# A change to a kernel

A Trainium2 kernel in raw Bass. Each change is traced through the code before it is run; then its result is given, and at the end why.

## The inputs

From the reference program:

~~~python
kernel_name = 'mk_xattn_seq_d1_seqx_r4_e9e1e8'
~~~

The reference program's inputs, by name, type and shape:

~~~text
x: float32 [4, 1024, 256]
ctx_1024: float32 [4, 77, 256]
L0_xattn_Wq: float32 [256, 256]
L0_xattn_Wkv: float32 [512, 256]
L0_xattn_Wo: float32 [256, 256]
L0_xattn_bo: float32 [256]
L0_xattn_ln_q_g: float32 [256]
L0_xattn_ln_q_b: float32 [256]
L0_xattn_ln_kv_g: float32 [256]
L0_xattn_ln_kv_b: float32 [256]
L0_xattn_W1: float32 [1024, 256]
L0_xattn_b1: float32 [1024]
L0_xattn_W2: float32 [256, 1024]
L0_xattn_b2: float32 [256]
~~~

## The kernel

This version passes the check below. Parts that the changes do not touch are left out, as marked.

~~~python
from contextlib import ExitStack
import concourse.bass as bass
from concourse import mybir
F32 = mybir.dt.float32
F32R = mybir.dt.float32r
ALU = mybir.AluOpType
ACT = mybir.ActivationFunctionType
AX = mybir.AxisListType
P = 128
B, NQ, NK, D = 4, 1024, 77, 256
H = 16
HD = D // H
DFF = 4 * D
C = 512
QT = C // P
KT = D // P
FT = DFF // P
NC = B * NQ // C
CPB = NQ // C
HPT = P // HD
NP = H // 2
QPT = P // 32
# ... lines 23 to 25 left out
EPS = 1e-5
GQ, BQ, GKV, BKV, B1 = 0, KT, 2 * KT, 3 * KT, 4 * KT
NPAR = 4 * KT + FT
# ... lines 29 to 32 left out
def first(c):
    return isinstance(c[0], int) and c == (0, 0)
def upto(c, n, k=0):
    i, u = c
    return i * (2 * n) + (n * u + k)
def build(nc, x, ctx_in, wqT, wkvT, woT, w1T, w2T, params, bo_d, b2_d, out):
    x_d = x.rearrange("b (h q p) d -> (b h) p q d", q=QT, p=P)
    out_d = out.rearrange("b (h q p) d -> (b h) p q d", q=QT, p=P)
    es = ExitStack()
    with es:
        def sb(name, shape, dt=F32):
            return es.enter_context(nc.sbuf_tensor(name, shape, dt))
        def sem(name):
            return es.enter_context(nc.semaphore(name))
        wq = [sb(f"wq_{s}", [P, KT, D], F32R) for s in ("hi", "lo")]
        wo = [sb(f"wo_{s}", [P, KT, D], F32R) for s in ("hi", "lo")]
        w1 = [sb(f"w1_{s}", [P, KT, DFF], F32R) for s in ("hi", "lo")]
        w2 = [sb(f"w2_{s}", [P, FT, D], F32R) for s in ("hi", "lo")]
        par = sb("par", [P, NPAR])
        q_bias = sb("q_bias", [P, KT])
        bo_row = sb("bo_row", [P, D])
        b2_row = sb("b2_row", [P, D])
        ident = sb("ident", [P, P])
        head_mask = sb("head_mask", [P, HPT])
        pick = sb("pick", [H, H, NK])
        neg_half = sb("neg_half", [P, QT])
        eps = sb("eps", [P, QT])
        k_split = [sb(f"k_{s}", [P, KT, B * NK], F32R) for s in ("hi", "lo")]
        k_diag = [sb(f"k_diag_{s}", [P, KT, HPT, NK], F32R) for s in ("hi", "lo")]
        k_stack = sb("k_stack", [KROWS, H, NK], F32R)
        v_all = sb("v_all", [NK, B, D])
        v_ones = sb("v_ones", [NK, H, 2, HD])
        xs = [sb(f"x_{u}", [P, QT, D]) for u in range(2)]
        stats = sb("stats", [P, QT, 6])
# ... lines 67 to 72 stand in the diff
        q_stack = sb("q_stack", [KROWS, NP, C], F32R)
        neg_max = sb("neg_max", [P, QT, H])
        neg_max_t = sb("neg_max_t", [H, C], F32R)
        probs = sb("probs", [P, PTR, 2, C])
        o_raw = sb("o_raw", [P, QT, C])
        rsum = sb("rsum", [P, QT, H])
        o_nat = xn
        x2 = [sb(f"x2_{u}", [P, QT, D]) for u in range(2)]
        x2t = [sb(f"x2t_{s}", [P, KT, C], F32R) for s in ("hi", "lo")]
        h_full = sb("h_full", [P, FT, C])
        h = [sb(f"h_{s}", [P, FT, C], F32R) for s in ("hi", "lo")]
        q_stack_v = q_stack[:, :, :].rearrange("p (t g) n -> p t g n", t=KT)
        k_stack_v = k_stack[:, :, :].rearrange("p (t g e) k -> p t g (e k)", t=KT, e=2)
        k_diag_v = [kd[:, :, :, :].rearrange("p t (g e) k -> p t g (e k)", e=2) for kd in k_diag]
        w1_raw = h_full[:, 0:4, :].rearrange("p f n -> p (f n)").rearrange("p (k n) -> p k n", k=KT)
        w2_raw = h_full[:, 4:8, :].rearrange("p f n -> p (f n)").rearrange("p (f n) -> p f n", f=FT)
        pv_flat = probs[:, :, :, :].rearrange("p a b n -> p (a b n)")
        wkv_raw = pv_flat[:, 0:1024].rearrange("p (k n) -> p k n", k=KT)
        wq_raw = pv_flat[:, 1024:1536].rearrange("p (k n) -> p k n", k=KT)
        wo_raw = pv_flat[:, 1536:2048].rearrange("p (k n) -> p k n", k=KT)
        or_flat = o_raw[:, :, :].rearrange("p a n -> p (a n)")
        ctx = or_flat[0:NK, 0:B * D].rearrange("p (b n) -> p b n", b=B)
        ctx_t = or_flat[:, B * D:B * D + KT * B * NK].rearrange("p (k n) -> p k n", k=KT)
        ps = es.enter_context(nc.psum_tensor("ps", [P, 8, 512], F32))
# ... lines 97 to 102 stand in the diff
            ident_zeroed ident_ready mask_set mask_low mask_ready pick_zeroed pick_ready pick_loaded half_set
            v_set ctx_stats ctx_mv ctx_var ctx_rstd ctx_normed ctx_ps ctx_t_ready
            kd_ps kd_hi_ready kd_lo_ready vd_ps v_ready qb_ps qb_ready wq_hi_ready wq_lo_ready
            wo_hi_ready wo_lo_ready w1_hi_ready w1_lo_ready w2_hi_ready w2_lo_ready
            k_diag_ready k_stack_loaded v_ones_ready
            stats_ready mv_ready var_ready rstd_ready xn_ready xbo_ready
            xt_ps xt_hi_ready xt_lo_ready q_ps q_hi_ready q_lo_ready q_stack_loaded
            s_ps max_ready mt_ps mt_ready st_ps exp_ready pv_ps o_raw_ready
            ot_ps rsum_ready o_nat_ready at_ps o_hi_ready o_lo_ready op_ps x2_ready
            x2t_ps x2_hi_ready x2_lo_ready x2b_ready h_ps h_full_ready h_hi_ready h_lo_ready
            y_ps y_ready""".split()
        S = {n: sem(n) for n in names}
        x_loaded = [sem(f"x_loaded_{u}") for u in range(2)]
        out_stored = [sem(f"out_stored_{u}") for u in range(2)]
        block = es.enter_context(nc.Block())
        FIRST = (0, 0)
        Q_DMAS, K_DMAS = 3 * QPT + 1, 3 * QPT
# ... lines 120 to 125 stand in the diff
                down = step(c, -2) if p is None or p >= 2 else None
                nxt = step(c, 1) if p is None or p + 1 < NC else None
# ... lines 128 to 134 stand in the diff
                for u in range(2):
                    phase((i, u))
            for p in range(6, NC + 2):
                phase((p // 2, p % 2), p)
        @block.sync
        def _(sp):
# ... lines 141 to 149 stand in the diff
                if down is not None:
                    i, u = down
                    sp.wait_ge(S["y_ready"], upto(down, 2, 2))
                    sp.dma_start(out_d[i * 2 + u], x2[u][:]).then_inc(out_stored[u], 16)
            def part2(tail, front, up, new_batch):
                if front is None:
                    return
                if tail is not None:
                    sp.wait_ge(S["st_ps"], upto(tail, NP, NP))
                if new_batch:
                    sp.wait_ge(S["k_diag_ready"], front[0] * 4 + 4)
                    for r, s in enumerate((0, 0, 1)):
                        for g in range(QPT):
                            sp.dma_start(f32(k_stack_v[32 * r:32 * r + 32, :, g, :]),
                                         f32(k_diag_v[s][32 * g:32 * g + 32, :, g, :])
                                         ).then_inc(S["k_stack_loaded"], 16)
                for r, s, ready in ((0, 0, "q_hi_ready"), (2, 0, "q_hi_ready"), (1, 1, "q_lo_ready")):
                    sp.wait_ge(S[ready], upto(front, KT, KT))
                    for g in range(QPT):
                        sp.dma_start(f32(q_stack_v[32 * r:32 * r + 32, :, g, :]), f32(qt[s][32 * g:32 * g + 32, :, :])
                                     ).then_inc(S["q_stack_loaded"], 16)
                sp.wait_ge(S["mt_ready"], upto(front, 1, 1))
                sp.dma_start(f32(q_stack[96:KROWS, :, :]),
                             f32(neg_max_t[:]).unsqueeze(1).broadcast_to([H, NP, C])
                             ).then_inc(S["q_stack_loaded"], 16)
                i, u = step(front, 1)
# ... lines 176 to 181 stand in the diff
        @block.gpsimd
        def _(pool):
            pool.memset(ident[:], 0.0).then_inc(S["ident_zeroed"], 1)
            pool.memset(head_mask[:], 1.0).then_inc(S["mask_set"], 1)
            pool.memset(pick[:], 0.0).then_inc(S["pick_zeroed"], 1)
            pool.memset(neg_half[:], -0.5).then_inc(S["half_set"], 1)
            pool.memset(eps[:], EPS).then_inc(S["half_set"], 1)
            pool.memset(v_ones[:], 1.0).then_inc(S["v_set"], 1)
# ... lines 190 to 193 left out
            pool.affine_select(out=head_mask[:], in_=head_mask[:], compare_op=ALU.is_ge, fill=0.0, base=0,
                               pattern=[[-HD, HPT]], channel_multiplier=1).then_inc(S["mask_low"], 1)
            pool.wait_ge(S["mask_low"], 1)
            pool.affine_select(out=head_mask[:], in_=head_mask[:], compare_op=ALU.is_ge, fill=0.0,
                               base=HD - 1, pattern=[[HD, HPT]], channel_multiplier=-1
                               ).then_inc(S["mask_ready"], 1)
            pool.wait_ge(S["pick_zeroed"], 1)
            pool.affine_select(out=pick[:], in_=pick[:], compare_op=ALU.not_equal, fill=1.0, base=0,
# ... lines 202 to 216 stand in the diff
                                   ALU.add).then_inc(S["xbo_ready"], 1)
# ... lines 218 to 232 stand in the diff
                    pool.wait_ge(S["x2t_ps"], upto(tail, KT, KT))
                    pool.tensor_tensor(x2[u][:], x2[u][:], b2_row[:].unsqueeze(1).broadcast_to([P, QT, D]),
                                       ALU.add).then_inc(S["x2b_ready"], 1)
# ... lines 236 to 253 stand in the diff
                if first(core):
                    act.wait_ge(S["wq_lo_ready"], KT)
                    act.wait_ge(S["wo_lo_ready"], 1)
                for g in range(NP):
                    act.wait_ge(S["st_ps"], upto(core, NP, g + 1))
                    if g >= PTR:
# ... lines 260 to 265 stand in the diff
                        return
                    for f in fs:
                        if f == 0:
                            if first(up):
                                act.wait_ge(S["w1_lo_ready"], 1)
                                act.wait_ge(S["w2_lo_ready"], 1)
                            else:
                                act.wait_ge(S["h_lo_ready"], upto(step(up, -1), FT // 2, FT // 2))
# ... lines 274 to 303 stand in the diff
                        act.wait_ge(S["at_ps"], upto(tail, KT, k + 1))
                        act.activation(xt[0][:, k, :], BANK[AB[k]], ACT.Copy).then_inc(S["o_hi_ready"], 1)
                silu(3, 4, 5, 6, 7)
                if tail is not None:
                    for k in range(KT):
                        act.wait_ge(S["x2t_ps"], upto(tail, KT, k + 1))
                        act.activation(x2t[0][:, k, :], BANK[AB[k]], ACT.Copy).then_inc(S["x2_hi_ready"], 1)
            phases(act, part1, part2)
        @block.vector
        def _(dve):
            dve.wait_ge(S["ctx_loaded"], 16)
            for b in range(B):
# ... lines 316 to 326 stand in the diff
                for q in range(QT):
                    dve.bn_stats(stats[:, q, :], xs[u][:, q, :]).then_inc(S["stats_ready"], 1)
                dve.wait_ge(S["stats_ready"], upto(c, QT, QT))
            def mean_var(c):
                for q in range(QT):
                    dve.bn_aggr(mv[:, q, :], stats[:, q, :]).then_inc(S["mv_ready"], 1)
            def normalise(c):
                _, u = c
                dve.wait_ge(S["rstd_ready"], upto(c, 1, 1))
# ... lines 336 to 356 stand in the diff
                                  ).then_inc(S["wq_hi_ready"], 1)
            for k in range(KT):
                dve.wait_ge(S["wq_hi_ready"], k + 1)
# ... lines 360 to 369 stand in the diff
                t = slice(2 * g, 2 * g + 2)
# ... lines 371 to 373 left out
                dve.tensor_tensor(h[1][:, t, :], h_full[:, t, :], f32(h[0][:, t, :]), ALU.subtract
                                  ).then_inc(S["h_lo_ready"], 1)
            def save_o(c, *js):
                if c is not None:
                    for j in js:
                        dve.wait_ge(S["pv_ps"], upto(c, QT, j + 1))
                        dve.tensor_copy(o_raw[:, j, :], BANK[AB[j % 2]]).then_inc(S["o_raw_ready"], 1)
            def part1(core, down, nxt):
                if nxt is not None:
                    stats_of(nxt)
                if down is not None:
# ... lines 385 to 394 stand in the diff
                    for s in range(2):
                        dve.wait_ge(S["y_ps"], upto(down, 2, s + 1))
                        y = x2[u][:, 2 * s:2 * s + 2, :]
# ... lines 398 to 424 stand in the diff
                        o_v = BANK[AB[q % 2]].rearrange("p (h e d) -> p h e d", h=H, e=2)
                        dve.reciprocal(rsum[:, q, :], o_v[:, :, 1, 0]).then_inc(S["rsum_ready"], 1)
                        dve.wait_ge(S["rsum_ready"], upto(tail, QT, q + 1))
                        dve.tensor_tensor(o_nat[:, q, :].rearrange("p (h d) -> p h d", h=H), o_v[:, :, 0, :],
                                          rsum[:, q, :].unsqueeze(2).broadcast_to([P, H, HD]), ALU.mult
                                          ).then_inc(S["o_nat_ready"], 1)
# ... lines 431 to 448 stand in the diff
                    i, u = tail
                    if not (isinstance(i, int) and i == 0):
                        dve.wait_ge(out_stored[u], i * 16)
                    dve.wait_ge(S["xbo_ready"], upto(tail, 1, 1))
                    for s in range(2):
                        dve.wait_ge(S["op_ps"], upto(tail, 2, s + 1))
                        q = slice(2 * s, 2 * s + 2)
# ... lines 456 to 466 stand in the diff
                    for k in range(KT):
                        dve.wait_ge(S["x2_hi_ready"], upto(tail, KT, k + 1))
                        dve.tensor_tensor(x2t[1][:, k, :], BANK[AB[k]], f32(x2t[0][:, k, :]), ALU.subtract
                                          ).then_inc(S["x2_lo_ready"], 1)
            phases(dve, part1, part2)
        @block.tensor
        def _(pe):
            def turn(dst, src, n=P):
                return pe.transpose(dst, src, ident[0:n, 0:n])
            pe.wait_ge(S["ident_ready"], 1)
            for k in range(KT):
                for b in range(B):
# ... lines 479 to 505 stand in the diff
                if j == 0 and not first(core):
                    pe.wait_ge(S["x2_lo_ready"], upto(step(core, -1), KT, KT))
                if j >= 2:
                    pe.wait_ge(S["o_raw_ready"], upto(core, QT, j - 1))
                pe.wait_ge(S["exp_ready"], upto(core, NP, 2 * j + 2))
                for n in range(4):
                    last = pe.matmul(BANK[AB[j % 2]][32 * n:32 * n + 32, :],
                                     v_ones[:, 4 * j + n, :, :].rearrange("k e d -> k (e d)"),
                                     probs[0:NK, (2 * j + n // 2) % PTR, n % 2, :], start=True, stop=True,
                                     tile_position=(0, 32 * n))
                last.then_inc(S["pv_ps"], 1)
            def part1(core, down, nxt):
                def down_tile(f):
# ... lines 519 to 526 left out
                    for s in range(2):
                        for q in range(2):
                            for n, (a, w) in enumerate(SPLITS):
                                last = pe.matmul(BANK[CD[s]][:, q * D:(q + 1) * D],
# ... lines 531 to 533 left out
                        if f == FT - 1:
                            last.then_inc(S["y_ps"], 1)
                down_tile(0)
                down_tile(1)
                for g in range(NP):
                    if core is not None:
                        if g == 0:
                            pe.wait_ge(S["q_stack_loaded"], upto(core, Q_DMAS * 16, Q_DMAS * 16))
                            if first(core):
                                pe.wait_ge(S["pick_loaded"], 16)
                            if core[1] == 0:
                                pe.wait_ge(S["k_stack_loaded"], core[0] * (K_DMAS * 16) + K_DMAS * 16)
                        if g >= 2:
                            pe.wait_ge(S["exp_ready"], upto(core, NP, g - 1))
                        for e in range(2):
# ... lines 549 to 554 stand in the diff
                        values(core, (g - 3) // 2)
            def part2(tail, front, up, new_batch):
                def up_tiles(*fs):
                    if up is None:
                        return
                    for f in fs:
                        if f == 0:
                            pe.wait_ge(S["x2_lo_ready"], upto(up, KT, KT))
# ... lines 563 to 569 stand in the diff
                        for n, (w, a) in enumerate(SPLITS):
                            for k in range(KT):
                                last = pe.matmul(BANK[CD[f % 2]], w1[w][:, k, f * P:(f + 1) * P], x2t[a][:, k, :],
                                                 start=(n == 0 and k == 0), stop=(n == 2 and k == KT - 1))
                        last.then_inc(S["h_ps"], 1)
                def turn_o(*qs):
                    if tail is None:
                        return
                    for q in qs:
# ... lines 579 to 581 left out
                            pe.wait_ge(S["o_nat_ready"], upto(tail, QT, q - 1))
# ... lines 583 to 630 stand in the diff
                    for k in range(KT):
                        for q in range(QT):
# ... lines 633 to 639 stand in the diff
                    pe.wait_ge(S["o_lo_ready"], upto(tail, KT, KT))
                    for s in range(2):
                        for q in range(2):
                            m = 0
                            for a, w in SPLITS:
                                for k in range(KT):
                                    last = pe.matmul(BANK[AB[s]][:, q * D:(q + 1) * D],
                                                     xt[a][:, k, (2 * s + q) * P:(2 * s + q + 1) * P], wo[w][:, k, :],
                                                     start=(m == 0), stop=(m == 3 * KT - 1))
# ... lines 649 to 665 stand in the diff
                    for k in range(KT):
                        for q in range(QT):
                            last = turn(BANK[AB[k]][:, q * P:(q + 1) * P], x2[u][:, q, k * P:(k + 1) * P])
                        last.then_inc(S["x2t_ps"], 1)
            phases(pe, part1, part2)
# ... lines 671 to 694 left out
~~~

## The check

Each version is built for the chip and then run in the instruction-level simulator with its race detector on. The run must end, and the outputs must be finite and agree with the reference within bounds. A version can fail by a data race, a semaphore race, a deadlock, NaN or inf, wrong values, a read of memory that it has not written, or a refusal by the build. The simulator fills memory that was never written with NaN and refuses most reads of bytes that still belong to an earlier tile.

## Change 1, to the kernel above

~~~diff
--- before.py
+++ after.py
@@ -67,6 +67,8 @@
         mv = sb("mv", [P, QT, 2])
         var_eps = sb("var_eps", [P, QT])
         rstd = sb("rstd", [P, QT])
+        ctx_mv = sb("ctx_mv", [NK, B, 2])
+        ctx_rstd = sb("ctx_rstd", [NK, B])
         xn = sb("xn", [P, QT, D])
         xt = [sb(f"xt_{s}", [P, KT, C], F32R) for s in ("hi", "lo")]
         qt = [sb(f"qt_{s}", [P, KT, C], F32R) for s in ("hi", "lo")]
@@ -97,6 +99,7 @@
         PAIR = [ps[:, 0:2, :], ps[:, 2:4, :]]
         BANK = {"A": ps[:, 4, :], "B": ps[:, 5, :], "C": ps[:, 6, :], "D": ps[:, 7, :]}
         AB, CD = "AB", "CD"
+        CD_BANKS = [BANK["C"], BANK["D"]]
         TURNED = [PAIR[0][:, 0, :], PAIR[1][:, 0, :]]
         PROJ = [PAIR[0][:, 1, :], PAIR[1][:, 1, :]]
         names = """ctx_loaded wkv_loaded wq_loaded wo_loaded w1_loaded w2_loaded par_loaded rows_loaded
@@ -120,6 +123,8 @@
         SPLITS = ((0, 0), (0, 1), (1, 0))
         def f32(ap):
             return ap.bitcast(F32)
+        def early(front):
+            return front is not None and isinstance(front[0], int) and front in ((0, 1), (1, 0))
         def phases(eng, part1, part2):
             def phase(c, p=None):
                 core = c if p is None or p < NC else None
@@ -128,7 +133,6 @@
                 up = step(c, -1) if p is None or 1 <= p <= NC else None
                 part1(core, down, nxt)
                 part2(core, nxt, up, c[1] == 1)
-            part2(None, FIRST, None, True)
             for p in (0, 1):
                 phase((0, p), p)
             with eng.Fori(1, 3) as i:
@@ -141,9 +145,9 @@
             sp.dma_start(ctx, ctx_in.rearrange("b k d -> k b d")).then_inc(S["ctx_loaded"], 16)
             sp.dma_start(xs[0][:], x_d[0]).then_inc(x_loaded[0], 16)
             sp.dma_start(wq_raw, wqT).then_inc(S["wq_loaded"], 16)
+            sp.dma_start(xs[1][:], x_d[1]).then_inc(x_loaded[1], 16)
             sp.dma_start(w1_raw, w1T).then_inc(S["w1_loaded"], 16)
             sp.dma_start(w2_raw, w2T).then_inc(S["w2_loaded"], 16)
-            sp.dma_start(xs[1][:], x_d[1]).then_inc(x_loaded[1], 16)
             sp.wait_ge(S["pick_ready"], 1)
             sp.dma_start(f32(k_stack[96:KROWS, :, :]), pick[:]).then_inc(S["pick_loaded"], 16)
             def part1(core, down, nxt):
@@ -176,6 +180,7 @@
                 if tail is not None and not (isinstance(i, int) and i * 2 + u >= NC):
                     sp.wait_ge(S["x2_ready"], upto(tail, 2, 2))
                     sp.dma_start(xs[u][:], x_d[i * 2 + u]).then_inc(x_loaded[u], 16)
+            part2(None, FIRST, None, True)
             phases(sp, part1, part2)
             for u in range(2):
                 sp.wait_ge(out_stored[u], 16 * (NC // 2))
@@ -202,15 +207,16 @@
                                pattern=[[-1, H], [0, NK]], channel_multiplier=1).then_inc(S["pick_ready"], 1)
             pool.wait_ge(S["half_set"], 2)
             pool.wait_ge(S["ctx_mv"], B)
-            pool.tensor_scalar(var_eps[0:NK, :], mv[0:NK, :, 1], EPS, None, ALU.add).then_inc(S["ctx_var"], 1)
+            pool.tensor_scalar(var_eps[0:NK, :], ctx_mv[:, :, 1], EPS, None, ALU.add).then_inc(S["ctx_var"], 1)
             pool.wait_ge(S["ctx_var"], 1)
-            pool.tensor_tensor(rstd[0:NK, :], var_eps[0:NK, :], neg_half[0:NK, :], ALU.pow
+            pool.tensor_tensor(ctx_rstd[:], var_eps[0:NK, :], neg_half[0:NK, :], ALU.pow
                                ).then_inc(S["ctx_rstd"], 1)
             def norm(c):
                 pool.wait_ge(S["mv_ready"], upto(c, QT, QT))
                 pool.tensor_tensor(var_eps[:], mv[:, :, 1], eps[:], ALU.add).then_inc(S["var_ready"], 1)
                 pool.wait_ge(S["var_ready"], upto(c, 1, 1))
                 pool.tensor_tensor(rstd[:], var_eps[:], neg_half[:], ALU.pow).then_inc(S["rstd_ready"], 1)
+            def add_bo(c):
                 pool.wait_ge(S["xn_ready"], upto(c, QT, QT))
                 _, u = c
                 pool.tensor_tensor(xs[u][:], xs[u][:], bo_row[:].unsqueeze(1).broadcast_to([P, QT, D]),
@@ -218,15 +224,33 @@
             def lo(dst, raw, hi, ready, done):
                 pool.wait_ge(S[ready], 1)
                 pool.tensor_tensor(dst, raw, hi, ALU.subtract).then_inc(S[done], 1)
+            def spread_keys(s, b):
+                for t in range(KT):
+                    kd = f32(k_split[s][:, t, bass.ds(b * NK, NK)])
+                    pool.tensor_tensor(k_diag[s][:, t, :, :], kd.unsqueeze(1).broadcast_to([P, HPT, NK]),
+                                       head_mask[:].unsqueeze(2).broadcast_to([P, HPT, NK]), ALU.mult
+                                       ).then_inc(S["k_diag_ready"], 1)
+            pool.wait_ge(S["ctx_rstd"], 1)
+            norm(FIRST)
+            pool.wait_ge(S["mask_ready"], 1)
+            pool.wait_ge(S["kd_lo_ready"], KT)
+            spread_keys(1, 0)
             pool.wait_ge(S["rows_loaded"], 32)
-            norm(FIRST)
             lo(wo[1][:], wo_raw, f32(wo[0][:]), "wo_hi_ready", "wo_lo_ready")
             norm((0, 1))
+            add_bo(FIRST)
             lo(w1[1][:], w1_raw, f32(w1[0][:]), "w1_hi_ready", "w1_lo_ready")
             lo(w2[1][:], w2_raw, f32(w2[0][:]), "w2_hi_ready", "w2_lo_ready")
+            add_bo((0, 1))
             def part1(core, down, nxt):
                 if nxt is not None and not (isinstance(nxt[0], int) and nxt[0] == 0):
                     norm(nxt)
+                    add_bo(nxt)
+                if nxt is not None and nxt[1] == 0:
+                    pool.wait_ge(S["s_ps"], upto(core, QT * KT, QT * KT))
+                    pool.wait_ge(S["k_stack_loaded"], nxt[0] * (K_DMAS * 16))
+                    spread_keys(0, nxt[0])
+                    spread_keys(1, nxt[0])
             def part2(tail, front, up, new_batch):
                 if tail is not None:
                     _, u = tail
@@ -236,18 +260,38 @@
             phases(pool, part1, part2)
         @block.scalar
         def _(act):
+            act.dma_start(par[:], params).then_inc(S["par_loaded"], 16)
             act.dma_start(wkv_raw, wkvT).then_inc(S["wkv_loaded"], 16)
-            act.dma_start(par[:], params).then_inc(S["par_loaded"], 16)
             act.dma_start(wo_raw, woT).then_inc(S["wo_loaded"], 16)
             act.dma_start(bo_row[:], bo_d).then_inc(S["rows_loaded"], 16)
             act.dma_start(b2_row[:], b2_d).then_inc(S["rows_loaded"], 16)
+            def place_values(b):
+                act.activation(v_ones[:, :, 0, :],
+                               v_all[:, bass.ds(b, 1), :].rearrange("k o (h d) -> k (o h) d", d=HD), ACT.Copy
+                               ).then_inc(S["v_ones_ready"], 1)
+            def turned_hi(c, banks):
+                for k in range(KT):
+                    act.wait_ge(S["xt_ps"], upto(c, KT, k + 1))
+                    act.activation(xt[0][:, k, :], banks[k], ACT.Copy).then_inc(S["xt_hi_ready"], 1)
+            def queries_hi(c, banks):
+                for t in range(KT):
+                    act.wait_ge(S["q_ps"], upto(c, KT, t + 1))
+                    act.activation(qt[0][:, t, :], banks[t], ACT.Identity, bias=q_bias[:, t:t + 1]
+                                   ).then_inc(S["q_hi_ready"], 1)
+            turned_hi(FIRST, TURNED)
+            act.wait_ge(S["qb_ready"], 1)
+            queries_hi(FIRST, PROJ)
+            act.wait_ge(S["wo_loaded"], 16)
+            act.activation(wo[0][:], wo_raw, ACT.Copy).then_inc(S["wo_hi_ready"], 1)
             for b in range(B):
                 act.wait_ge(S["vd_ps"], b + 1)
-                act.activation(v_all[:, b, :], BANK["AB"[b % 2]][0:NK, 0:D], ACT.Copy).then_inc(S["v_ready"], 1)
-            def weights_hi():
-                for w, raw, name in ((wo, wo_raw, "wo"), (w1, w1_raw, "w1"), (w2, w2_raw, "w2")):
-                    act.wait_ge(S[name + "_loaded"], 16)
-                    act.activation(w[0][:], raw, ACT.Copy).then_inc(S[name + "_hi_ready"], 1)
+                act.activation(v_all[:, b, :], BANK[AB[b % 2]][0:NK, 0:D], ACT.Copy).then_inc(S["v_ready"], 1)
+            act.wait_ge(S["v_set"], 1)
+            act.wait_ge(S["v_ready"], B)
+            place_values(0)
+            for w, raw, name in ((w1, w1_raw, "w1"), (w2, w2_raw, "w2")):
+                act.wait_ge(S[name + "_loaded"], 16)
+                act.activation(w[0][:], raw, ACT.Copy).then_inc(S[name + "_hi_ready"], 1)
             def part1(core, down, nxt):
                 if core is None:
                     return
@@ -260,6 +304,10 @@
                         act.wait_ge(S["pv_ps"], upto(core, QT, (g - PTR) // 2 + 1))
                     act.activation(probs[0:NK, g % PTR, :, :], PAIR[g % 2][0:NK], ACT.Exp, scale=SCALE
                                    ).then_inc(S["exp_ready"], 1)
+                    if early(nxt) and g == 1:
+                        turned_hi(nxt, CD_BANKS)
+                    if early(nxt) and g == 5:
+                        queries_hi(nxt, CD_BANKS)
             def part2(tail, front, up, new_batch):
                 def silu(*fs):
                     if up is None:
@@ -274,30 +322,14 @@
                         act.wait_ge(S["h_ps"], upto(up, FT, f + 1))
                         act.activation(h_full[:, f, :], BANK[CD[f % 2]], ACT.Silu,
                                        bias=par[:, B1 + f:B1 + f + 1]).then_inc(S["h_full_ready"], 1)
-                if front is not None:
-                    if new_batch:
-                        b = front[0]
-                        if tail is None:
-                            act.wait_ge(S["v_set"], 1)
-                            act.wait_ge(S["v_ready"], B)
-                        else:
-                            act.wait_ge(S["pv_ps"], upto(tail, QT, QT))
-                        act.activation(v_ones[:, :, 0, :],
-                                       v_all[:, bass.ds(b, 1), :].rearrange("k o (h d) -> k (o h) d", d=HD), ACT.Copy
-                                       ).then_inc(S["v_ones_ready"], 1)
-                    for k in range(KT):
-                        act.wait_ge(S["xt_ps"], upto(front, KT, k + 1))
-                        act.activation(xt[0][:, k, :], TURNED[k], ACT.Copy).then_inc(S["xt_hi_ready"], 1)
+                if front is not None and new_batch:
+                    act.wait_ge(S["pv_ps"], upto(tail, QT, QT))
+                    place_values(front[0])
+                if front is not None and not early(front):
+                    turned_hi(front, TURNED)
                 silu(0, 1)
-                if front is not None:
-                    if tail is None:
-                        act.wait_ge(S["qb_ready"], 1)
-                    for t in range(KT):
-                        act.wait_ge(S["q_ps"], upto(front, KT, t + 1))
-                        act.activation(qt[0][:, t, :], PROJ[t], ACT.Identity, bias=q_bias[:, t:t + 1]
-                                       ).then_inc(S["q_hi_ready"], 1)
-                if tail is None and front is not None:
-                    weights_hi()
+                if front is not None and not early(front):
+                    queries_hi(front, PROJ)
                 silu(2)
                 if tail is not None:
                     for k in range(KT):
@@ -316,11 +348,7 @@
                 dve.bn_stats(stats[0:NK, b, :], ctx[:, b, :]).then_inc(S["ctx_stats"], 1)
             for b in range(B):
                 dve.wait_ge(S["ctx_stats"], b + 1)
-                dve.bn_aggr(mv[0:NK, b, :], stats[0:NK, b, :]).then_inc(S["ctx_mv"], 1)
-            dve.wait_ge(S["ctx_rstd"], 1)
-            for b in range(B):
-                dve.tensor_scalar(ctx[:, b, :], ctx[:, b, :], mv[0:NK, b, 0:1], rstd[0:NK, b:b + 1],
-                                  ALU.subtract, ALU.mult).then_inc(S["ctx_normed"], 1)
+                dve.bn_aggr(ctx_mv[:, b, :], stats[0:NK, b, :]).then_inc(S["ctx_mv"], 1)
             def stats_of(c):
                 i, u = c
                 dve.wait_ge(x_loaded[u], i * 16 + 16)
@@ -336,21 +364,37 @@
                 for q in range(QT):
                     dve.tensor_scalar(xn[:, q, :], xs[u][:, q, :], mv[:, q, 0:1], rstd[:, q:q + 1],
                                       ALU.subtract, ALU.mult).then_inc(S["xn_ready"], 1)
+            def turned_lo(c, banks, k):
+                dve.wait_ge(S["xt_hi_ready"], upto(c, KT, k + 1))
+                dve.tensor_tensor(xt[1][:, k, :], banks[k], f32(xt[0][:, k, :]), ALU.subtract
+                                  ).then_inc(S["xt_lo_ready"], 1)
+            def queries_lo(c, banks, t):
+                dve.wait_ge(S["q_hi_ready"], upto(c, KT, t + 1))
+                dve.scalar_tensor_tensor(out=qt[1][:, t, :], in0=banks[t], scalar=q_bias[:, t:t + 1],
+                                         in1=f32(qt[0][:, t, :]), op0=ALU.add, op1=ALU.subtract
+                                         ).then_inc(S["q_lo_ready"], 1)
+            def find_max(c, q):
+                for t in range(KT):
+                    dve.wait_ge(S["s_ps"], upto(c, QT * KT, KT * q + t + 1))
+                    dve.tensor_reduce(neg_max[:, q, HPT * t:HPT * t + HPT].rearrange("p (a h) -> p a h", a=2),
+                                      PAIR[t][:, :, 0:HPT // 2 * NK].rearrange("p a (h k) -> p a h k", k=NK),
+                                      AX.X, ALU.max, negate=True).then_inc(S["max_ready"], 1)
+            def turned_max(c):
+                dve.wait_ge(S["mt_ps"], upto(c, 1, 1))
+                dve.tensor_copy(neg_max_t[:], TURNED[0][0:H, :]).then_inc(S["mt_ready"], 1)
+            dve.wait_ge(S["ctx_mv"], B)
             stats_of(FIRST)
             mean_var(FIRST)
+            dve.wait_ge(S["ctx_rstd"], 1)
+            for b in range(B):
+                dve.tensor_scalar(ctx[:, b, :], ctx[:, b, :], ctx_mv[:, b, 0:1], ctx_rstd[:, b:b + 1],
+                                  ALU.subtract, ALU.mult).then_inc(S["ctx_normed"], 1)
+            normalise(FIRST)
             dve.wait_ge(S["par_loaded"], 16)
             for k in range(KT):
                 dve.wait_ge(S["ctx_ps"], k + 1)
                 dve.tensor_scalar(ctx_t[:, k, :], BANK[AB[k]][:, 0:B * NK], par[:, GKV + k:GKV + k + 1],
                                   par[:, BKV + k:BKV + k + 1], ALU.mult, ALU.add).then_inc(S["ctx_t_ready"], 1)
-            normalise(FIRST)
-            for t in range(KT):
-                dve.wait_ge(S["kd_ps"], t + 1)
-                dve.tensor_copy(k_split[0][:, t, :], BANK[CD[t]][:, 0:B * NK]).then_inc(S["kd_hi_ready"], 1)
-            for t in range(KT):
-                dve.wait_ge(S["kd_hi_ready"], t + 1)
-                dve.tensor_tensor(k_split[1][:, t, :], BANK[CD[t]][:, 0:B * NK], f32(k_split[0][:, t, :]),
-                                  ALU.subtract).then_inc(S["kd_lo_ready"], 1)
             dve.wait_ge(S["wq_loaded"], 16)
             for k in range(KT):
                 dve.tensor_scalar(wq[0][:, k, :], wq_raw[:, k, :], par[:, GQ + k:GQ + k + 1], None, ALU.mult
@@ -360,10 +404,28 @@
                 dve.scalar_tensor_tensor(out=wq[1][:, k, :], in0=wq_raw[:, k, :], scalar=par[:, GQ + k:GQ + k + 1],
                                          in1=f32(wq[0][:, k, :]), op0=ALU.mult, op1=ALU.subtract
                                          ).then_inc(S["wq_lo_ready"], 1)
+            for k in range(KT):
+                turned_lo(FIRST, TURNED, k)
             dve.wait_ge(S["qb_ps"], 1)
-            dve.tensor_copy(q_bias[:], BANK["C"][:, 0:KT]).then_inc(S["qb_ready"], 1)
+            dve.tensor_copy(q_bias[:], BANK["A"][:, 0:KT]).then_inc(S["qb_ready"], 1)
+            for t in range(KT):
+                dve.wait_ge(S["kd_ps"], t + 1)
+                dve.tensor_copy(k_split[0][:, t, :], BANK[CD[t]][:, 0:B * NK]).then_inc(S["kd_hi_ready"], 1)
+            for t in range(KT):
+                dve.wait_ge(S["kd_hi_ready"], t + 1)
+                dve.tensor_tensor(k_split[1][:, t, :], BANK[CD[t]][:, 0:B * NK], f32(k_split[0][:, t, :]),
+                                  ALU.subtract).then_inc(S["kd_lo_ready"], 1)
             dve.wait_ge(S["mask_ready"], 1)
-            dve.wait_ge(S["kd_lo_ready"], KT)
+            for t in range(KT):
+                kd = f32(k_split[0][:, t, 0:NK])
+                dve.tensor_tensor(k_diag[0][:, t, :, :], kd.unsqueeze(1).broadcast_to([P, HPT, NK]),
+                                  head_mask[:].unsqueeze(2).broadcast_to([P, HPT, NK]), ALU.mult
+                                  ).then_inc(S["k_diag_ready"], 1)
+            for t in range(KT):
+                queries_lo(FIRST, PROJ, t)
+            for q in range(QT):
+                find_max(FIRST, q)
+            turned_max(FIRST)
             def split_h(c, g):
                 if g == 0 and not first(c):
                     dve.wait_ge(S["y_ps"], upto(step(c, -1), 2, 2))
@@ -385,10 +447,17 @@
                     split_h(down, 3)
                 if nxt is not None:
                     mean_var(nxt)
+                if early(nxt):
+                    normalise(nxt)
+                    for k in range(KT):
+                        turned_lo(nxt, CD_BANKS, k)
                 save_o(core, 0)
-                if nxt is not None:
+                if nxt is not None and not early(nxt):
                     normalise(nxt)
                 save_o(core, 1)
+                if early(nxt):
+                    for t in range(KT):
+                        queries_lo(nxt, CD_BANKS, t)
                 if down is not None:
                     _, u = down
                     dve.wait_ge(S["x2b_ready"], upto(down, 1, 1))
@@ -398,27 +467,10 @@
                         dve.tensor_tensor(y, BANK[CD[s]].rearrange("p (q d) -> p q d", q=2), y, ALU.add
                                           ).then_inc(S["y_ready"], 1)
             def part2(tail, front, up, new_batch):
-                def find_max(q):
-                    for t in range(KT):
-                        dve.wait_ge(S["s_ps"], upto(front, QT * KT, KT * q + t + 1))
-                        dve.tensor_reduce(neg_max[:, q, HPT * t:HPT * t + HPT].rearrange("p (a h) -> p a h", a=2),
-                                          PAIR[t][:, :, 0:HPT // 2 * NK].rearrange("p a (h k) -> p a h k", k=NK),
-                                          AX.X, ALU.max, negate=True).then_inc(S["max_ready"], 1)
-                if front is not None:
-                    if new_batch:
-                        b = front[0]
-                        for s in range(2):
-                            for t in range(KT):
-                                kd = f32(k_split[s][:, t, bass.ds(b * NK, NK)])
-                                dve.tensor_tensor(k_diag[s][:, t, :, :], kd.unsqueeze(1).broadcast_to([P, HPT, NK]),
-                                                  head_mask[:].unsqueeze(2).broadcast_to([P, HPT, NK]), ALU.mult
-                                                  ).then_inc(S["k_diag_ready"], 1)
                 for k in range(KT):
                     save_o(tail, 2 + k)
-                    if front is not None:
-                        dve.wait_ge(S["xt_hi_ready"], upto(front, KT, k + 1))
-                        dve.tensor_tensor(xt[1][:, k, :], TURNED[k], f32(xt[0][:, k, :]), ALU.subtract
-                                          ).then_inc(S["xt_lo_ready"], 1)
+                    if front is not None and not early(front):
+                        turned_lo(front, TURNED, k)
                 if tail is not None:
                     for q in range(QT):
                         dve.wait_ge(S["ot_ps"], upto(tail, QT, q + 1))
@@ -431,18 +483,18 @@
                 if up is not None:
                     split_h(up, 0)
                 if front is not None:
-                    for t in range(KT):
-                        dve.wait_ge(S["q_hi_ready"], upto(front, KT, t + 1))
-                        dve.scalar_tensor_tensor(out=qt[1][:, t, :], in0=PROJ[t], scalar=q_bias[:, t:t + 1],
-                                                 in1=f32(qt[0][:, t, :]), op0=ALU.add, op1=ALU.subtract
-                                                 ).then_inc(S["q_lo_ready"], 1)
+                    if early(front):
+                        find_max(front, 0)
+                    else:
+                        for t in range(KT):
+                            queries_lo(front, PROJ, t)
                 if tail is not None:
                     for k in range(KT):
                         dve.wait_ge(S["o_hi_ready"], upto(tail, KT, k + 1))
                         dve.tensor_tensor(xt[1][:, k, :], BANK[AB[k]], f32(xt[0][:, k, :]), ALU.subtract
                                           ).then_inc(S["o_lo_ready"], 1)
                 if front is not None:
-                    find_max(0)
+                    find_max(front, 1 if early(front) else 0)
                 if up is not None:
                     split_h(up, 1)
                 if tail is not None:
@@ -456,11 +508,9 @@
                         dve.tensor_tensor(x2[u][:, q, :], BANK[AB[s]].rearrange("p (q d) -> p q d", q=2),
                                           xs[u][:, q, :], ALU.add).then_inc(S["x2_ready"], 1)
                 if front is not None:
-                    find_max(1)
-                    find_max(2)
-                    find_max(3)
-                    dve.wait_ge(S["mt_ps"], upto(front, 1, 1))
-                    dve.tensor_copy(neg_max_t[:], TURNED[0][0:H, :]).then_inc(S["mt_ready"], 1)
+                    for q in range(2 if early(front) else 1, QT):
+                        find_max(front, q)
+                    turned_max(front)
                 if up is not None:
                     split_h(up, 2)
                 if tail is not None:
@@ -479,27 +529,65 @@
                     pe.wait_ge(S["ctx_normed"], b + 1)
                     last = turn(BANK[AB[k]][:, b * NK:(b + 1) * NK], ctx[:, b, k * P:(k + 1) * P], NK)
                 last.then_inc(S["ctx_ps"], 1)
+            def turn_x(c, banks, k):
+                pe.wait_ge(S["xn_ready"], upto(c, QT, QT))
+                for q in range(QT):
+                    last = turn(banks[k][:, q * P:(q + 1) * P], xn[:, q, k * P:(k + 1) * P])
+                last.then_inc(S["xt_ps"], 1)
+            def project_q(c, banks):
+                pe.wait_ge(S["xt_lo_ready"], upto(c, KT, KT))
+                for t in range(KT):
+                    for n, (w, a) in enumerate(SPLITS):
+                        for k in range(KT):
+                            last = pe.matmul(banks[t], wq[w][:, k, t * P:(t + 1) * P], xt[a][:, k, :],
+                                             start=(n == 0 and k == 0), stop=(n == 2 and k == KT - 1))
+                    last.then_inc(S["q_ps"], 1)
+            def scores(c, q, new_batch):
+                for t in range(KT):
+                    if q > 0:
+                        pe.wait_ge(S["max_ready"], upto(c, QT * KT, KT * (q - 1) + t + 1))
+                    else:
+                        pe.wait_ge(S["q_lo_ready"], upto(c, KT, t + 1))
+                        if new_batch:
+                            pe.wait_ge(S["k_diag_ready"], 4 if first(c) else c[0] * 4 + t + 1)
+                    for a in range(2):
+                        last = pe.matmul(PAIR[t][:, a, 0:HPT // 2 * NK], qt[0][:, t, q * P:(q + 1) * P],
+                                         k_diag[0][:, t, HPT // 2 * a:HPT // 2 * (a + 1), :],
+                                         start=True, stop=True)
+                    last.then_inc(S["s_ps"], 1)
+            def turn_max(c):
+                pe.wait_ge(S["max_ready"], upto(c, QT * KT, QT * KT))
+                for q in range(QT):
+                    last = turn(TURNED[0][0:H, q * P:(q + 1) * P], neg_max[:, q, :])
+                last.then_inc(S["mt_ps"], 1)
+            for k in range(KT):
+                turn_x(FIRST, TURNED, k)
             pe.wait_ge(S["ctx_t_ready"], KT)
+            pe.wait_ge(S["wq_loaded"], 16)
+            pe.wait_ge(S["par_loaded"], 16)
+            for t in range(KT):
+                for k in range(KT):
+                    last = pe.matmul(BANK["A"][:, t:t + 1], wq_raw[:, k, t * P:(t + 1) * P],
+                                     par[:, BQ + k:BQ + k + 1], start=(k == 0), stop=(k == KT - 1))
+            last.then_inc(S["qb_ps"], 1)
             pe.wait_ge(S["wkv_loaded"], 16)
             for t in range(KT):
                 for k in range(KT):
                     last = pe.matmul(BANK[CD[t]][:, 0:B * NK], wkv_raw[:, k, t * P:(t + 1) * P], ctx_t[:, k, :],
                                      start=(k == 0), stop=(k == KT - 1))
                 last.then_inc(S["kd_ps"], 1)
-            for b in range(B):
-                if b >= 2:
-                    pe.wait_ge(S["v_ready"], b - 1)
+            pe.wait_ge(S["wq_lo_ready"], KT)
+            project_q(FIRST, PROJ)
+            pe.wait_ge(S["qb_ready"], 1)
+            for q in range(QT):
+                scores(FIRST, q, True)
+                if q >= 2:
+                    pe.wait_ge(S["v_ready"], q - 1)
                 for k in range(KT):
-                    last = pe.matmul(BANK[AB[b % 2]][0:NK, 0:D], ctx_t[:, k, b * NK:(b + 1) * NK],
+                    last = pe.matmul(BANK[AB[q % 2]][0:NK, 0:D], ctx_t[:, k, q * NK:(q + 1) * NK],
                                      wkv_raw[:, k, D:2 * D], start=(k == 0), stop=(k == KT - 1))
                 last.then_inc(S["vd_ps"], 1)
-            pe.wait_ge(S["wq_loaded"], 16)
-            pe.wait_ge(S["kd_lo_ready"], KT)
-            for t in range(KT):
-                for k in range(KT):
-                    last = pe.matmul(BANK["C"][:, t:t + 1], wq_raw[:, k, t * P:(t + 1) * P],
-                                     par[:, BQ + k:BQ + k + 1], start=(k == 0), stop=(k == KT - 1))
-            last.then_inc(S["qb_ps"], 1)
+            turn_max(FIRST)
             def values(core, j):
                 if j == 0 and core[1] == 0:
                     pe.wait_ge(S["v_ones_ready"], core[0] + 1)
@@ -549,6 +637,11 @@
                             last = pe.matmul(PAIR[g % 2][0:NK, e, :], k_stack[:, 2 * g + e, :], q_stack[:, g, :],
                                              start=True, stop=True)
                         last.then_inc(S["st_ps"], 1)
+                    if early(nxt) and g == 1:
+                        for k in range(KT):
+                            turn_x(nxt, CD_BANKS, k)
+                    if early(nxt) and g == 5:
+                        project_q(nxt, CD_BANKS)
                     if g + 2 < FT:
                         down_tile(g + 2)
                     if core is not None and g % 2 == 1 and g >= 3:
@@ -563,7 +656,9 @@
                             if first(up):
                                 pe.wait_ge(S["w1_lo_ready"], 1)
                         if f < 2:
-                            if not first(up):
+                            if first(up):
+                                pe.wait_ge(S["q_lo_ready"], upto((1, 0), KT, KT))
+                            else:
                                 pe.wait_ge(S["y_ready"], upto(step(up, -1), 2, f + 1))
                         else:
                             pe.wait_ge(S["h_full_ready"], upto(up, FT, f - 1))
@@ -583,48 +678,27 @@
                         for j in range(QT):
                             last = turn(BANK[AB[q % 2]][:, j * P:(j + 1) * P], o_raw[:, j, q * P:(q + 1) * P])
                         last.then_inc(S["ot_ps"], 1)
-                def scores(q):
-                    if front is None:
-                        return
-                    for t in range(KT):
-                        if q > 0:
-                            pe.wait_ge(S["max_ready"], upto(front, QT * KT, KT * (q - 1) + t + 1))
-                        else:
-                            pe.wait_ge(S["q_lo_ready"], upto(front, KT, t + 1))
-                            if new_batch:
-                                pe.wait_ge(S["k_diag_ready"], front[0] * 4 + t + 1)
-                        for a in range(2):
-                            last = pe.matmul(PAIR[t][:, a, 0:HPT // 2 * NK], qt[0][:, t, q * P:(q + 1) * P],
-                                             k_diag[0][:, t, HPT // 2 * a:HPT // 2 * (a + 1), :],
-                                             start=True, stop=True)
-                        last.then_inc(S["s_ps"], 1)
-                def turn_x(k):
-                    if front is None:
-                        return
-                    if tail is not None:
-                        pe.wait_ge(S["exp_ready"], upto(tail, NP, NP - 1 + k))
-                    pe.wait_ge(S["xn_ready"], upto(front, QT, QT))
-                    for q in range(QT):
-                        last = turn(TURNED[k][:, q * P:(q + 1) * P], xn[:, q, k * P:(k + 1) * P])
-                    last.then_inc(S["xt_ps"], 1)
-                turn_x(0)
+                def front_scores(*qs):
+                    if front is not None:
+                        for q in qs:
+                            scores(front, q, new_batch)
+                turned = front is None or early(front)
+                if not turned:
+                    pe.wait_ge(S["exp_ready"], upto(tail, NP, NP - 1))
+                    turn_x(front, TURNED, 0)
                 if tail is not None:
                     values(tail, 3)
-                turn_x(1)
+                if not turned:
+                    pe.wait_ge(S["exp_ready"], upto(tail, NP, NP))
+                    turn_x(front, TURNED, 1)
                 up_tiles(0)
                 turn_o(0, 1)
                 up_tiles(1)
+                if turned:
+                    front_scores(0)
                 turn_o(2, 3)
-                if front is not None:
-                    if tail is None:
-                        pe.wait_ge(S["wq_lo_ready"], KT)
-                    pe.wait_ge(S["xt_lo_ready"], upto(front, KT, KT))
-                    for t in range(KT):
-                        for n, (w, a) in enumerate(SPLITS):
-                            for k in range(KT):
-                                last = pe.matmul(PROJ[t], wq[w][:, k, t * P:(t + 1) * P], xt[a][:, k, :],
-                                                 start=(n == 0 and k == 0), stop=(n == 2 and k == KT - 1))
-                        last.then_inc(S["q_ps"], 1)
+                if not turned:
+                    project_q(front, PROJ)
                 up_tiles(2)
                 if tail is not None:
                     pe.wait_ge(S["o_nat_ready"], upto(tail, QT, QT))
@@ -633,7 +707,7 @@
                             last = turn(BANK[AB[k]][:, q * P:(q + 1) * P], o_nat[:, q, k * P:(k + 1) * P])
                         last.then_inc(S["at_ps"], 1)
                 up_tiles(3)
-                scores(0)
+                front_scores(1 if turned else 0)
                 if tail is not None:
                     if first(tail):
                         pe.wait_ge(S["wo_lo_ready"], 1)
@@ -649,17 +723,15 @@
                                     m += 1
                         last.then_inc(S["op_ps"], 1)
                 up_tiles(4)
-                scores(1)
+                if not turned:
+                    front_scores(1)
                 up_tiles(5)
-                scores(2)
+                front_scores(2)
                 up_tiles(6)
-                scores(3)
+                front_scores(3)
                 up_tiles(7)
                 if front is not None:
-                    pe.wait_ge(S["max_ready"], upto(front, QT * KT, QT * KT))
-                    for q in range(QT):
-                        last = turn(TURNED[0][0:H, q * P:(q + 1) * P], neg_max[:, q, :])
-                    last.then_inc(S["mt_ps"], 1)
+                    turn_max(front)
                 if tail is not None:
                     pe.wait_ge(S["x2_ready"], upto(tail, 2, 2))
                     _, u = tail
~~~

### Trace

1. Hunks in order.
   - Adds `ctx_mv` [77,4,2] and `ctx_rstd` [77,4], plus the alias `CD_BANKS` (banks 6, 7).
   - Adds `early`, true for (0,1) and (1,0).
   - `part2(None, FIRST, None, True)` leaves `phases`; only SP calls it now.
   - SP loads x1 before w1 and w2.
   - Pool splits `norm` from `add_bo` and takes over `spread_keys`.
   - ACT gets an inline prologue, and the early fronts are turned and projected at g==1 and g==5.
   - DVE gets the same, with reordered `find_max`.
   - PE gets the same, with new waits in `up_tiles` and `exp_ready` waits only when not `turned`.

2. Space. Bytes per partition:
   - The weights take 40960. The small tables from `par` to `eps` take 7624, reaching 48584.
   - `k_split` 4928, `k_diag` 9856, `k_stack` 4928, `v_all` 4096, `v_ones` 2048 and `xs` 8192 reach 82632.
   - Statistics 160 and the new 48 reach 82840.
   - `xn` 4096, `xt` 8192, `qt` 8192, `q_stack` 16384, `neg_max` 256 and `neg_max_t` 2048 reach 122008.
   - `probs` is PTR*4096, with PTR left out. With 4 the sum is 138392.
   - `o_raw`, `rsum`, `x2`, `x2t`, `h_full` and `h` bring it to 212376, against about 208 KiB.
   - Rounding the six tiny tensors to 32 bytes adds 104. It fits, and PTR=5 would not have fitted before either.

3. Context statistics. `bn_aggr(ctx_mv[:, b, :]...)` writes them; Pool waits `ctx_mv` 4 and reads `ctx_mv[:, :, 1]` [77,4]. Does `stats_of(FIRST)` overwrite `stats` too soon? `dve.wait_ge(S["ctx_mv"], B)` stands before it. Does `norm(FIRST)` overwrite `var_eps` too soon? `pool.wait_ge(S["ctx_rstd"], 1)` precedes it. Both close. The in-place ctx scaling follows `ctx_stats` 4 and `ctx_rstd` 1.

4. `norm((0, 1))` writes `rstd` with no preceding `xn_ready` wait, since `add_bo(FIRST)` now comes after it. Can DVE still be reading `rstd` in `normalise(FIRST)`? Pool waits `mv_ready` 8. DVE issues those `bn_aggr` in phase 0, after `turned_lo(FIRST)` waited `xt_hi_ready`, which follows `xt_ps`, which follows `xn_ready` 4. The chain orders it. `norm((1,0))` comes after `add_bo((0,1))`, which waits `xn_ready` 8.

5. Prologue banks on PE.
   - ctx goes to A and B, x to banks 0 and 2. The q bias goes to A after `ctx_t_ready` 2, kd to C and D, and the projection to 1 and 3.
   - `scores(FIRST,0)` overwrites banks 0 to 3. `xt_lo_ready` 2 and `q_lo_ready` t+1 show both readers of each bank done.
   - Value matmuls on A come after `qb_ready`; q=2 waits `v_ready` 1 and q=3 waits 2.
   - The first `values` on A waits `v_ones_ready` 1, which ACT signals after `v_ready` 4.

6. `k_diag_ready` is incremented by DVE (2, hi) and Pool (2, lo), unordered with each other. Can a wait be met by either? The batch 0 waits are 4, in PE's `4 if first(c)` and SP's `front[0] * 4 + 4`, so all four increments are needed. Batch 1 comes from Pool alone: hi gives 5 and 6, lo gives 7 and 8. PE waits 5 and 6, SP waits 8. Before batch 1, Pool waits `s_ps` 16 and `k_stack_loaded` 192 (12 DMAs), so the readers are finished. The full 16 of each of the 12 DMAs means the data has landed, as the Trainium skill's DMA page states. For batch 3 the value is 576, also complete.

7. Prologue for a cycle.
   - Pool's `spread_keys(1,0)` needs `kd_lo_ready` 2. DVE reaches it after `qb_ps`, PE's bias matmul after `ctx_t_ready`.
   - ACT waits `qb_ready`, then `q_ps`. PE's projection needs `wq_lo` and `xt_lo`, both earlier on DVE than `qb_ps`.
   - Pool then waits `wo_hi_ready`, on ACT after `queries_hi(FIRST)`, and `mv_ready` 8, on DVE after `turned_max(FIRST)`. That one needs scores, which need `k_diag_ready` 4, already behind Pool.
   - Nothing loops back.

8. Phase 0, part 1.
   - PE at g=1 writes C and D by `turn_x((0,1), CD_BANKS, k)`. Earlier readers were the kd copies; `k_diag_ready` 4 follows `kd_lo_ready` 2.
   - ACT serves it after exp 1, DVE before `save_o(core, 0)`. At g=5 PE waits `xt_lo_ready` 4, then projects into C and D.
   - ACT's exp 4 wants at most `pv_ps` 1 with four slots; `values(core,0)` was issued at g=3. `values(core,1)` follows the projection, and `queries_hi` comes before exp 6. No block.

9. Buffers rewritten early.
   - `qt` was read by SP's stack DMAs. PE at g=0 waited `q_stack_loaded` for the core, and `q_ps` follows.
   - `xn` is also `o_nat`. `normalise((0,1))` follows `turned_lo(FIRST)`. The later `o_nat` write follows `turned_lo((0,1))`, hence `xt_ps` 4.
   - In phase 1, `normalise((1,0))` follows DVE's `o_hi_ready` waits, which follow `at_ps`.
   - `xt` for (1,0) follows the output projection on PE, whose order the Trainium skill's TensorE page gives for matmuls.

10. Part 2, early front. The `exp_ready` waits before the turns are gone. Do `front_scores(0)` overwrite pairs still read by exp? `values(tail, 3)` comes first and waits `2 * j + 2` = 8, all exps. DVE runs all `o_nat`, `find_max` 0, `o_lo`, `find_max` 1, x2, `find_max` 2 and 3. PE runs scores 0, turns 2 and 3, at, scores 1, op, scores 2 and 3. Each wait looks backward on the other queue.

11. Phase 1 banks C and D. `turn_x((1,0))` follows `scores((0,1),0)`, which waited `q_lo_ready` 4. The up tiles then wait `upto((1, 0), KT, KT)` = 4 + 2 = 6, the last reader. That replaces a missing `y_ready` predecessor. In the loop `early` is false because `i` is no int, and TURNED and PROJ are used as before. Last trips: front None gives `turned` true, and the scores do nothing.

12. Raw staging. Exp overwrites `wkv_raw`, `wq_raw` and `wo_raw` in `probs`. ACT has seen `vd_ps` 4, then waits `wq_lo_ready` 2 and `wo_lo_ready` 1. `ctx_t` in `o_raw` is free by `pv_ps` 1. Pool has no PSUM operand among its new ones.

13. The tensors `ctx_mv` and `ctx_rstd` bear the names of two semaphores. The Python dictionary `S` keeps them apart; whether the builder minds is not shown.

14. Forecast: no fault was found. The riskiest new access is the early use of C and D, closed by `pe.wait_ge(S["q_lo_ready"], upto((1, 0), KT, KT))`. The next is the shared `k_diag_ready`, closed by waiting for the full 4. The version is expected to pass.

Verdict before the run: it passes the check (chance of passing: 84 in 100).

### Result

The version passed the check.

## Why change 1 passed

A near version failed with a data race:

~~~text
RaceCondition: Single-core race (core 0)
WRITE(var_eps) without proper synchronization with prior op READ(var_eps) which is Pool instruction #17, but this WRITE is only synchronized with Pool instructions through #16.
Prior Instruction I-316 :  PL TensorTensor wait:S[ctx_var]>=1 out=[dt.float32@ctx_rstd_set:[[4, 77], [1, 4]]] in=[dt.float32@var_eps_set:[[4, 77], [1, 4]], dt.float32@neg_half_set:[[4, 77], [1, 4]]] op=AluOpType.pow  update:S[ctx_rstd]++1
Current Instruction I-318 :  PL TensorTensor wait:S[mv_ready]>=4 out=[dt.float32@var_eps_set:[[4, 128], [1, 4]]] in=[dt.float32@mv_set+1:[[8, 128], [2, 4]], dt.float32@eps_set:[[4, 128], [1, 4]]] op=AluOpType.add  update:S[var_ready]++1
~~~

From that version to this one (the hunks that bear on the fault; 4 others are left out):

~~~diff
--- before.py
+++ after.py
@@ -232,5 +230,6 @@
                     pool.tensor_tensor(k_diag[s][:, t, :, :], kd.unsqueeze(1).broadcast_to([P, HPT, NK]),
                                        head_mask[:].unsqueeze(2).broadcast_to([P, HPT, NK]), ALU.mult
-                                       ).then_inc(S[("k_diag_hi_ready", "k_diag_lo_ready")[s]], 1)
+                                       ).then_inc(S["k_diag_ready"], 1)
+            pool.wait_ge(S["ctx_rstd"], 1)
             norm(FIRST)
             pool.wait_ge(S["mask_ready"], 1)
~~~

The easiest break is `var_eps`. Pool's context `pow` reads `var_eps[0:NK, :]`, and the first instruction of `norm(FIRST)` writes all of `var_eps`. The near version lacked `pool.wait_ge(S["ctx_rstd"], 1)` before `norm(FIRST)`. Its message names this pair: I-316 reads, I-318 writes after only `S[mv_ready]>=4`, synchronized through Pool instruction #16 instead of #17. The added wait covers #17.

In the kernel before the change, DVE waited `ctx_rstd` 1 before `mean_var(FIRST)`, so `mv_ready` 4 already implied the read was over. Now `mean_var(FIRST)` precedes that DVE wait, and `mv_ready` carries nothing about I-316.

The rule comes from the message: Pool program order alone does not order a read before a later overwrite. The Trainium skill's GPSIMD page describes stale reads where a different core wrote the partitions. Both operands here start at partition 0, so each core meets its own partitions. The checker is stricter than the page; harm on a chip is not run.

The merged `k_diag_ready` also holds. DVE and Pool each add 2 for batch 0, and PE and SP wait for all 4. Later batches are Pool's alone. The near run stopped at `var_eps`, so it says nothing about its split semaphores.

The trace in hindsight. The forecast was right. Step 3 decided it: it asked whether `norm(FIRST)` overwrites `var_eps` too soon and closed it with the very line the near version lacked. Steps 5, 6 and 11 closed the bank reuse and the shared counter: waits of 4 for batch 0, `s_ps` 16, `k_stack_loaded` 192 and 576, `q_lo_ready` 6. Steps 2 and 8 rested on `PTR` being 4, which is left out; the sum 212376 recounts, against about 208 KiB. The pass settles that the space fits, and that tensors and semaphores may share the names `ctx_mv` and `ctx_rstd`, the doubt of step 13.

To carry over. When a producer is moved ahead of a wait on its own queue, check what that wait carried to other engines through the producer's semaphore, including an overwrite of scratch that Pool itself read just before.
